# A change to a kernel

A Trainium2 kernel in raw Bass. Each change is traced through the code before it is run; then its result is given, and at the end why.

## The inputs

From the reference program:

~~~python
kernel_name = 'mk_flamingo_gated_d2_seqx_r8_46c3a9'
~~~

The reference program's inputs, by name, type and shape:

~~~text
x: float32 [16, 128, 256]
ctx_2048: float32 [16, 128, 256]
mask_Bx1x2048_fk1: float32 [16, 1, 256]
g_xattn: float32 [2]
g_ffn: float32 [2]
L0_xattn_Wq: float32 [128, 128]
L0_xattn_bq: float32 [128]
L0_xattn_Wk: float32 [128, 128]
L0_xattn_bk: float32 [128]
L0_xattn_Wv: float32 [128, 128]
L0_xattn_bv: float32 [128]
L0_ffn_gate_w: float32 [1024, 256]
L0_ffn_gate_b: float32 [1024]
L0_ffn_val_w: float32 [1024, 256]
L0_ffn_val_b: float32 [1024]
L0_ffn_out_w: float32 [256, 1024]
L0_ffn_out_b: float32 [256]
L1_xattn_q_w: float32 [256, 2048]
L1_xattn_q_b: float32 [2048]
L1_xattn_k_w: float32 [256, 2048]
L1_xattn_k_b: float32 [2048]
L1_xattn_v_w: float32 [256, 2048]
L1_xattn_v_b: float32 [2048]
L1_xattn_ki_w: float32 [256, 2048]
L1_xattn_ki_b: float32 [2048]
L1_xattn_vi_w: float32 [256, 2048]
L1_xattn_vi_b: float32 [2048]
L1_xattn_o_w: float32 [2048, 256]
L1_xattn_o_b: float32 [256]
L1_xattn_nq_s: float32 [2048]
L1_xattn_nkt_s: float32 [2048]
L1_xattn_nki_s: float32 [2048]
L1_ffn_positions: int32 [2, 128]
L1_ffn_ln1_w: float32 [256]
L1_ffn_ln2_w: float32 [256]
L1_ffn_q_w: float32 [3072, 256]
L1_ffn_kv_w: float32 [4160, 256]
L1_ffn_o_w: float32 [256, 2048]
L1_ffn_gate_w: float32 [16, 256]
L1_ffn_w1: float32 [16, 352, 256]
L1_ffn_w2: float32 [16, 256, 176]
L1_ffn_sh_gu_w: float32 [704, 256]
L1_ffn_sh_down_w: float32 [256, 352]
~~~

## The kernel

This version passes the check below. Parts that the changes do not touch are left out, as marked.

~~~python
import numpy as np
from contextlib import ExitStack
import concourse.bass as bass
from concourse import mybir
from concourse.bass import ds
F32 = mybir.dt.float32
F32R = mybir.dt.float32r
BF16 = mybir.dt.bfloat16
ALU = mybir.AluOpType
ACT = mybir.ActivationFunctionType
AX = mybir.AxisListType
P = 128
BATCHES, TOKENS, DIM = 16, 128, 256
KT = DIM // P
NEG = 1.0e6
A_HEADS, A_HD = 16, 8
A_SLOTS = 4
A_TILES = A_HEADS // A_SLOTS
A_ROWS = P // A_SLOTS
A_ROOT = float(A_HD) ** 0.5
# ... lines 21 to 33 left out
    def sem(self, name):
        self.sems.append(self.nc.alloc_semaphore(f"{self.tag}_{name}"))
        return self.sems[-1]
def after(eng, sem, value):
    if not (isinstance(value, int) and value <= 0):
        eng.wait_ge(sem, value)
# ... lines 40 to 51 left out
    x = stack.enter_context(nc.sbuf_tensor("x_sb", [P, BATCHES, DIM], F32))
# ... lines 53 to 62 left out
A_LAG = 24
A_BUFS = 4
# ... lines 65 to 72 left out
        self.ld_w = s.sem("ld_wk"), s.sem("ld_wq")
# ... lines 74 to 89 left out
def attend_channels(nc, res, io, gate, work):
    x_sb, ident = res["x"], res["ident"]
    with ExitStack() as stack:
# ... lines 93 to 95 left out
        wraw = s.sb("wraw", [P, 2 * 512 + P])
        wh = s.sb("wh", [P, 2 * 512 + P], F32R)
        wl = s.sb("wl", [P, 2 * 512 + P], F32R)
# ... lines 99 to 103 left out
        ecst = s.sb("ecst", [4 * BATCHES, 2])
# ... lines 105 to 123 left out
        ks = s.sb("ks", [P, A_BUFS, A_TILES, DIM], F32R)
# ... lines 125 to 127 left out
        PR = 8
        prob = s.sb("prob", [P, PR, 2, DIM])
        early = prob[0:4, :, :, :].rearrange("p a t n -> p (a t n)")
        braw, bhi = early[:, 0:1152], early[:, 1152:2304].bitcast(F32R)
# ... lines 132 to 134 left out
        add = s.sb("add", [P, DIM])
        S1_BANKS = 3
        proj = [s.ps(f"proj{k}", [P, 2, DIM]) for k in range(2)]
        s1 = [s.ps(f"s1_{k}", [P, 2, DIM]) for k in range(S1_BANKS)]
        s2 = [s.ps(f"s2_{k}", [P, 2, DIM]) for k in range(2)]
        out = s.ps("out", [P, 2, DIM])
        ld_w, ld_b, ld_e, ld_g = s.sem("ld_w"), s.sem("ld_b"), s.sem("ld_e"), s.sem("ld_g")
        ld_x, ld_c, ld_m = ([s.sem(f"{n}{k}") for k in range(2)] for n in ("ld_x", "ld_c", "ld_m"))
        w_hi, w_lo, b_hi, b_ext = s.sem("w_hi"), s.sem("w_lo"), s.sem("b_hi"), s.sem("b_ext")
# ... lines 144 to 151 left out
        q_hi, k_hi, v_ready = s.sem("q_hi"), s.sem("k_hi"), s.sem("v_ready")
        q_stack, k_stack = s.sem("q_stack"), s.sem("k_stack")
        s1_psum, max_ready = s.sem("s1_psum"), s.sem("max_ready")
        mT_psum, mT_ready = s.sem("mT_psum"), s.sem("mT_ready")
        m_in = [s.sem(f"m_in{p}") for p in range(2)]
        s2_psum, prob_ready = s.sem("s2_psum"), s.sem("prob_ready")
# ... lines 158 to 162 left out
        U = A_HEADS
        ALL = BATCHES * U
        FIRST = 4
        SLOTS = range(-U, ALL + 4 * U)
        def unit1(t):
            return divmod(t, U) if 0 <= t < ALL else None
        def unit2(t):
            return divmod(t - A_LAG, U) if 0 <= t - A_LAG < ALL else None
        def built(t):
            return t // U + 1 if t // U + 1 < BATCHES else None
# ... lines 173 to 183 stand in the diff
            return b if (t - A_LAG - 30) % U == 0 and 0 <= b < BATCHES else None
        def prepared(t):
# ... lines 186 to 192 stand in the diff
            return (5 * b + ORDER.index(f"{kind}{part}")) % 2
        def freed(eng, b, kind, part):
            k = 5 * b + ORDER.index(f"{kind}{part}") - 2
            if k < 0:
                return
            pb, i = divmod(k, 5)
            if i < 2:
                eng.wait_ge(q_stack, 2 * pb + i + 1)
            elif i < 4:
                eng.wait_ge(k_stack, 2 * pb + i - 1)
            else:
                eng.wait_ge(v_ready, pb + 1)
        def s1_use(b, u):
            return (U + 1) * b + u + (1 if u >= 2 else 0)
        def s1_free(eng, use):
# ... lines 208 to 212 left out
            else:
                eng.wait_ge(max_ready, min(U * b + (i if i < 2 else i - 1) + 1, ALL))
# ... lines 215 to 219 left out
        with nc.Block() as block:
            @block.sync
            def _(sp):
                lo, rest = slice(0, FIRST), slice(FIRST, BATCHES)
                sp.dma_start(x_sb[:, lo, :], io["x"][lo].rearrange("b p n -> p b n")).then_inc(ld_x[0], 16)
                sp.dma_start(wraw[:, 0:512], io["a_wq4"]).then_inc(ld_w, 16)
                sp.dma_start(wraw[:, 512:1024], io["a_wk4"]).then_inc(ld_w, 16)
# ... lines 227 to 238 stand in the diff
                def maxima(b):
                    sp.wait_ge(mT_ready, b + 1)
                    for r in range(A_SLOTS):
                        row = A_ROWS * r + 27
                        sp.dma_start(qs[row:row + 1, b % A_BUFS, :, :].bitcast(F32),
# ... lines 244 to 269 left out
            def _(pool):
# ... lines 271 to 273 left out
                def centre_x(b):
                    pool.wait_ge(ld_m[b >= FIRST], 16)
# ... lines 276 to 278 left out
                def centre_c(b):
                    pool.wait_ge(ld_m[b >= FIRST], 16)
                    pool.wait_ge(ld_c[b >= FIRST], 16)
# ... lines 282 to 310 left out
                pool.tensor_tensor(rstd[:, 0:FIRST], var[:, 0:FIRST], half[:, 0:FIRST], ALU.pow).then_inc(rstd_ready, 1)
# ... lines 312 to 317 left out
                for t in SLOTS:
# ... lines 319 to 325 left out
                    if t == REST_POW:
                        pool.wait_ge(var_ready, 2)
                        pool.tensor_tensor(rstd[:, FIRST:BATCHES], var[:, FIRST:BATCHES], half[:, FIRST:BATCHES], ALU.pow)\
                            .then_inc(rstd_ready, 1)
                    if closed(t) is not None and closed(t) < BATCHES - 1:
                        close(closed(t))
            @block.scalar
# ... lines 333 to 349 stand in the diff
                    act.activation(xn[:, b % 2, :], x_sb[:, b, :], ACT.Identity, scale=rstd[:, b:b + 1],
                                   bias=nbias[:, b:b + 1]).then_inc(xn_ready, 1)
# ... lines 352 to 356 left out
                def round_piece(b, kind, part):
# ... lines 358 to 361 left out
                    else:
                        act.wait_ge(q_stack, 2 * b + part + 1)
                    act.activation(hi[:, part, :, :], proj[bank_of(b, kind, part)][:, :, :], ACT.Copy).then_inc(hi_s, 1)
                def read_v(b):
# ... lines 366 to 368 left out
                    act.activation(vT[:, b % A_BUFS, :, :, 0:A_HD],
                                   proj[bank_of(b, "v", 0)][:, :, 0:P].rearrange("p t (h d) -> p t h d", h=A_HEADS),
                                   ACT.Copy).then_inc(v_ready, 1)
                def read_maxima(b):
# ... lines 373 to 376 left out
                    act.activation(mT[:, b % 2, :], s1[use % S1_BANKS][0:A_HEADS, 0, :], ACT.Copy, scale=-1.0)\
                        .then_inc(mT_ready, 1)
                def gated_mask(b):
                    act.wait_ge(ld_m[b >= FIRST], 16)
                    after(act, x_done, 3 * (b - 2) + 2)
                    act.activation(tgm[:, b % 2, :], tm[:, b, :], ACT.Copy, scale=tg[:, 0:1]).then_inc(tgm_ready, 1)
                def exponential(w):
                    if w % A_SLOTS == 0:
                        after(act, out_psum, w // A_SLOTS + 1 - PR // A_SLOTS)
# ... lines 386 to 392 stand in the diff
                    if half == 0 and b >= 2:
                        act.wait_ge(sent[b % 2], 128 * (b // 2))
                    act.activation(osb[:, b % 2, 2 * half:2 * half + 2, :], out[:, :, :], ACT.Copy)\
# ... lines 396 to 420 left out
            def _(pe):
                def project(b, kind, part, j):
                    psum_s, k = (q_psum, 0) if kind == "q" else (k_psum, 1)
                    h, l = ((xh, xl), (ch, cl))[k]
                    if j == 0:
                        freed(pe, b, kind, part)
                        pe.wait_ge((xl_ready, cl_ready)[k], b + 1)
                        if b == 0 and k == 0 and part == 0:
                            pe.wait_ge(w_lo, 1)
# ... lines 430 to 451 left out
                def first(b, u, t):
                    j, r = divmod(u, A_SLOTS)
                    rows = slice(A_ROWS * r, A_ROWS * r + A_ROWS)
                    use = s1_use(b, u)
                    if t == 0:
                        if u % 8 == 0:
                            pe.wait_ge(q_stack, 2 * b + u // 8 + 1)
                            pe.wait_ge(k_stack, 2 * b + u // 8 + 1)
# ... lines 460 to 464 left out
                def second(b, v, t):
                    j, r = v // A_SLOTS, (v + 2) % A_SLOTS
                    rows = slice(A_ROWS * r, A_ROWS * r + A_ROWS)
                    w = U * b + v
# ... lines 469 to 476 stand in the diff
                def turn_maxima(b):
                    use = (U + 1) * (b + 1) + 2
                    pe.wait_ge(max_ready, U * (b + 1))
                    s1_free(pe, use)
                    for t in range(2):
                        mm = pe.transpose(s1[use % S1_BANKS][0:A_HEADS, 0, P * t:P * t + P], mx[:, b % 2, t, :], ident[:, :])
                    mm.then_inc(mT_psum, 1)
                def weigh(b, j):
                    pe.wait_ge(prob_ready, U * b + A_SLOTS * (j + 1))
                    if j == 0:
                        pe.wait_ge(v_ready, b + 1)
# ... lines 488 to 498 left out
                def turn_over(bank, count):
                    for n in range(count):
                        pe.matmul(bank, ident[:, :], ident[:, :], start=True, stop=True)
                turn_over(out[:, 0, 0:P], WARM)
                for t in SLOTS:
# ... lines 504 to 513 left out
                    u, b = t % U, built(t)
                    if b is not None:
                        if u in (0, 4, 8, 12):
                            project(b, *PIECES[u], 0)
# ... lines 518 to 533 stand in the diff
                    for n in range(a, b):
                        dve.bn_stats(stats[:, n, :], x_sb[:, n, :]).then_inc(ln_own, 1)
                def condense(a, b, base):
# ... lines 537 to 541 left out
                def mean_bias(a, b, k):
                    dve.wait_ge(rstd_ready, k + 1)
                    dve.scalar_tensor_tensor(nbias[:, a:b], mv[:, a:b, 0], -1.0, rstd[:, a:b], ALU.mult, ALU.mult)\
# ... lines 545 to 565 stand in the diff
                    hi_s, stack_s, k = (q_hi, q_stack, 0) if kind == "q" else (k_hi, k_stack, 1)
                    t = (qs, ks)[k]
                    dve.wait_ge(hi_s, 2 * b + part + 1)
                    after(dve, s2_psum, U * (b - A_BUFS + 1))
                    dve.scalar_tensor_tensor(t[:, b % A_BUFS, 2 * part:2 * part + 2, :], hi[:, part, :, :].bitcast(F32),
                                             cst[:, k:k + 1], proj[bank_of(b, kind, part)][:, :, :],
                                             ALU.mult, ALU.add).then_inc(stack_s, 1)
                def take_max(b, u):
                    dve.wait_ge(s1_psum, U * b + u + 1)
# ... lines 575 to 594 left out
                for t in SLOTS:
# ... lines 596 to 600 left out
                    if t < 0 and u % 4 == 2:
                        n = FIRST + 3 * (u // 4)
                        dve.wait_ge(ld_x[1], 16)
# ... lines 604 to 615 left out
def bit_linear_ffn(nc, res, gate_w, val_w, out_w, bias, bias_part, out_b, gate, blank_rows, work):
    x_sb, ident = res["x"], res["ident"]
    HID = 4 * DIM
    HT = HID // P
    HALF = HID // 2
    FIRST = 4
    POOLED = 4
    with ExitStack() as stack:
        s = Scope(nc, stack, "b")
        raw = s.sb("raw", [P, 3, KT * HID])
# ... lines 626 to 628 left out
        braw = s.sb("braw", [3, 2, HID])
# ... lines 630 to 678 left out
        ld_w = [s.sem(f"ld_w{k}") for k in range(3)]
        ld_b, ld_s = s.sem("ld_b"), s.sem("ld_s")
# ... lines 681 to 702 left out
        with nc.Block() as block:
            @block.sync
            def _(sp):
# ... lines 706 to 719 left out
                slots, results, fill, filled = blank_rows
# ... lines 721 to 1105 left out
GB = 4
GROUPS = BATCHES // GB
QUADS = HEADS // 4
GT = GB * TOKENS
UNITS = GROUPS * 4
def prepare_tokens(nc, x_sb, ident, xn, xTh, xTl, eps, weight=None, centre=False, fetch=None, saved=None):
# ... lines 1112 to 1118 left out
        wb = s.sb("wb", [P, DIM])
# ... lines 1120 to 1205 left out
        FIRST = 4
        SPAN = 4 * TOKENS
        raw, rkb = work.turned_context(), work.key_rows()
# ... lines 1209 to 1224 left out
        ld_c, ld_b = loads
# ... lines 1226 to 1377 left out
                def mean_bias(k, a, b):
                    dve.wait_ge(rstd_ready, k + 1)
                    dve.scalar_tensor_tensor(nbias[:, a:b], mv[:, a:b, 0], -1.0, rstd[:, a:b], ALU.mult, ALU.mult)\
                        .then_inc(nbias_ready, 1)
# ... lines 1382 to 1469 left out
def attend_tokens(nc, tag, x_sb, ident, q_parts, kv_parts, first, cols, gate, rowmul, rqs, nrqs, spare=None):
    normed = cols is not None
    QC = 4 * HD
    with ExitStack() as stack:
# ... lines 1474 to 1483 left out
        if spare is None:
            prob = s.sb("prob", [P, 2, GB, TOKENS])
            pT = s.sb("turned", [P, 2, GB, TOKENS])
        else:
            prob, pT = (spare[:, 2 * GT * k:2 * GT * k + 2 * GT].rearrange("p (n b t) -> p n b t", n=2, b=GB)
# ... lines 1489 to 1507 left out
        ld_o, ld_b = s.sem("ld_o"), s.sem("ld_b")
# ... lines 1509 to 1513 left out
        v_psum, v_ready = s.sem("v_psum"), s.sem("v_ready")
        s_psum, s_read, mx_ready, nb_ready = (s.sem(n) for n in ("s_psum", "s_read", "mx_ready", "nb_ready"))
        exp_ready, rsum_ready, prob_ready = (s.sem(n) for n in ("exp_ready", "rsum_ready", "prob_ready"))
# ... lines 1517 to 1533 left out
        with nc.Block() as block:
# ... lines 1535 to 1561 left out
            def _(act):
# ... lines 1563 to 1585 left out
                def copy_k(t, h):
# ... lines 1587 to 1589 left out
                    if normed:
                        ins = act.activation(o, i_, ACT.Identity, bias=bqk[:, 1, h:h + 1])
                    else:
                        ins = act.activation(o, i_, ACT.Copy)
                    ins.then_inc(k_ready, 1)
                def exponentials(t, k):
                    g_, p = k // 4, k % 2
                    act.wait_ge(nb_ready, t + 1)
                    for b in range(GB):
                        r = GB * g_ + b
                        ins = act.activation(prob[:, p, b, :], prob[:, p, b, :], ACT.Exp, bias=nb[:, p, b:b + 1],
                                             scale=rqs[:, r:r + 1], accum_out=sums[:, p, b:b + 1])
# ... lines 1602 to 1606 left out
                def round_oT(t, k):
                    act.wait_ge(oT_psum, t + 1)
                    after(act, acc_psum, t - 1)
                    if normed:
                        ins = act.activation(oT_h[:, k % 2, :, :], oT_ps[:, :, :], ACT.Identity,
                                             bias=bv[:, k % 4:k % 4 + 1])
                    else:
                        ins = act.activation(oT_h[:, k % 2, :, :], oT_ps[:, :, :], ACT.Copy)
# ... lines 1615 to 1757 left out
            def _(dve):
# ... lines 1759 to 1765 left out
                def scale_k(i, h):
# ... lines 1767 to 1769 left out
                    for n in range(2):
                        for kt in range(KT):
                            ins = dve.tensor_tensor(raw_qk[:, 1, kt, c], raw_qk[:, 1, kt, c], knorm[:, n, c], ALU.mult)
# ... lines 1773 to 1777 left out
                def split_qk(i, h):
                    dve.wait_ge(wqk_hi, i * 4 + h + 1)
                    c = slice(HD * h, HD * h + HD)
                    for kt in range(KT):
                        ins = dve.tensor_tensor(wqkv_l[:, 0:2, kt, c], raw_qk[:, :, kt, c],
# ... lines 1783 to 1798 left out
                def copy_q(t, h):
                    dve.wait_ge(qk_psum, 2 * t + 1)
                    after(dve, s_psum, t - 1)
                    if normed:
                        ins = dve.tensor_scalar(qk[:, h % 2, 0, :], qk_ps[0][:, :], bqk[:, 0, h:h + 1], None, ALU.add)
                    else:
                        ins = dve.tensor_copy(qk[:, h % 2, 0, :], qk_ps[0][:, :])
# ... lines 1806 to 1825 left out
                def rest_oT(t, k):
                    dve.wait_ge(oT_hi, t + 1)
                    o, i_, hi = oT_l[:, k % 2, :, :], oT_ps[:, :, :], oT_h[:, k % 2, :, :].bitcast(F32)
                    if normed:
                        ins = dve.scalar_tensor_tensor(o, i_, bv[:, k % 4:k % 4 + 1], hi, ALU.add, ALU.subtract)
                    else:
                        ins = dve.tensor_tensor(o, i_, hi, ALU.subtract)
# ... lines 1833 to 1860 left out
                if normed:
                    dve.wait_ge(ld_b, 32)
# ... lines 1863 to 1875 left out
                dve.wait_ge(x_added, GROUPS * QUADS)
def text_free_attention(nc, res, work, ctx_in, w, cols, key_norm, out_b, gate):
    x_sb, ident = res["x"], res["ident"]
    with ExitStack() as stack:
# ... lines 1880 to 1886 left out
        first = QuadWeights(nc, stack, "cw", w, key_norm)
        with ExitStack() as inner:
# ... lines 1889 to 1893 left out
            loads = ld_c, ld_b = i.sem("ld_c"), i.sem("ld_b")
            def fetch(sp):
                sp.dma_start(ctx_sb[:, :, 0:DIM], ctx_in.rearrange("b p n -> p b n")).then_inc(ld_c, 16)
                sp.dma_start(ob[:, :], out_b.broadcast_to([P, DIM])).then_inc(ld_b, 16)
                sp.dma_start(g[:, :], gate.broadcast_to([P, 1])).then_inc(ld_b, 16)
# ... lines 1899 to 1902 left out
EXPERTS, EXPERT_HID, SHARED_HID, TOPK = 16, 176, 352, 4
QHD = 192
PAIRS_ALL = BATCHES * TOKENS * TOPK
# ... lines 1906 to 1912 stand in the diff
D_COLS = 2 * DIM
EARLY, SHARED, BEFORE = 5, 9, 12
# ... lines 1915 to 1917 left out
TABLE = 80
PLANE = BATCHES * TOKENS
PLANES = 4
Y_BUFS = 4
class ExpertWeights:
    def __init__(self, nc, stack, w, w2):
# ... lines 1924 to 1926 left out
        self.raw = s.sb("raw", [P, RAW_BUFS, W_COLS])
# ... lines 1928 to 1930 left out
        self.rows = s.sb("rows", [P, X_OWN, ROW])
        self.loose = s.sb("loose", [P, X_LOOSE * ROW])
# ... lines 1933 to 1936 left out
        self.ld_e = [s.sem(f"ld_e{k}") for k in range(RAW_BUFS)]
        self.w_hi, self.w_lo = s.sem("w_hi"), s.sem("w_lo")
    def load(self, sp, e):
        sp.dma_start(self.raw[:, e % RAW_BUFS, :], self.w[e]).then_inc(self.ld_e[e % RAW_BUFS], 16)
# ... lines 1941 to 1949 left out
    def fetched(self, eng, t):
        eng.wait_ge(self.x_in[t % X_SEMS], 16 * (t // X_SEMS + 1))
# ... lines 1952 to 1956 left out
    def split_hi(self, act, big, e):
        act.wait_ge(self.ld_e[e % RAW_BUFS], 16 * (e // RAW_BUFS + 1))
        act.activation(big[:, 2 * W_COLS * e:2 * W_COLS * e + W_COLS], self.raw[:, e % RAW_BUFS, :], ACT.Copy)\
           .then_inc(self.w_hi, 1)
    def split_lo(self, dve, big, e):
        c = 2 * W_COLS * e
        dve.wait_ge(self.w_hi, e + 1)
        dve.tensor_tensor(big[:, c + W_COLS:c + 2 * W_COLS], self.raw[:, e % RAW_BUFS, :],
                          big[:, c:c + W_COLS].bitcast(F32), ALU.subtract).then_inc(self.w_lo, 1)
def sort_and_share(nc, x_sb, ident, first, big, ln2, gate_w, gu_w, down_w, consts, gate, slots, filled):
    PAD = EXPERTS + 4
    DEEP = 8
# ... lines 1969 to 1984 left out
    with ExitStack() as stack:
        s = Scope(nc, stack, "e")
        cons = s.sb("cons", [P, P + BATCHES * TOPK])
        steps = s.sb("steps", [P, EXPERTS * EXPERTS + 3 * TABLE + P])
        g = s.sb("g", [P, 1])
        wb = s.sb("wb", [P, DIM])
# ... lines 1991 to 1998 left out
        rows = first.rows
# ... lines 2000 to 2013 left out
        stairs = s.sb("stairs", [P, EXPERTS, EXPERTS])
        ends = s.sb("ends", [P, EXPERTS])
        base = s.sb("base", [P, EXPERTS])
        place = sh
        first4 = s.sb("first4", [P, BATCHES, 8])
        tile_of = s.sb("tile_of", [P, BATCHES, TOPK])
        lane_of = s.sb("lane_of", [P, BATCHES, TOPK])
# ... lines 2021 to 2026 stand in the diff
        silu = first.loose[:, names_end:names_end + 2 * GT].rearrange("p (a t) -> p a t", a=2)
        hid = silu
# ... lines 2029 to 2041 left out
        consts_set, own, shifted, exp_ready = s.sem("consts_set"), s.sem("own"), s.sem("shifted"), s.sem("exp_ready")
        tanh_ready, tri_ready, chosen_ready = s.sem("tanh_ready"), s.sem("tri_ready"), s.sem("chosen_ready")
# ... lines 2044 to 2049 stand in the diff
        table_own = s.sem("table_own")
        FREED = {n: -(-((n + 1 - EARLY) * 2 * W_COLS) // (2 * KT * GT)) for n in range(EARLY, SHARED)}
        SPLIT_HI = {6: 5, 7: 6, 9: 7, 10: 8}
# ... lines 2053 to 2055 left out
        with nc.Block() as block:
            @block.sync
            def _(sp):
                sp.dma_start(wb[:, :], ln2.broadcast_to([P, DIM])).then_inc(ld_n, 16)
                sp.dma_start(raw_g[:, :, :], gate_w).then_inc(ld_g, 16)
                sp.dma_start(cons[:, :], consts[:, 0:P + BATCHES * TOPK]).then_inc(ld_c, 16)
                sp.dma_start(steps[:, :], consts[:, P + BATCHES * TOPK:]).then_inc(ld_c, 16)
                sp.dma_start(g[:, :], gate.broadcast_to([P, 1])).then_inc(ld_t, 16)
                sp.dma_start(raw_gu[:, :], gu_w).then_inc(ld_s, 16)
                sp.dma_start(raw_d[:, :], down_w).then_inc(ld_s, 16)
                for n in range(RAW_BUFS):
                    first.load(sp, n)
# ... lines 2068 to 2074 stand in the diff
                    first.load(sp, n)
            @block.gpsimd
            def _(pool):
# ... lines 2078 to 2181 left out
            def _(act):
# ... lines 2183 to 2186 left out
                    act.activation(silu[r, t % 2, :], g_ps[t % 2][r, :], ACT.Silu).then_inc(silu_ready, 1)
                def round_hid(t):
                    r = slice(0, width(t % SH_TILES))
# ... lines 2190 to 2195 stand in the diff
                    act.wait_ge(turned_psum, m + 1)
                    act.activation(xTh[m // PG][:, :, 2 * P * (m % PG):2 * P * (m % PG) + 2 * P],
                                   turned[m % 4][:, :, :, :].rearrange("p k b t -> p k (b t)"), ACT.Copy).then_inc(x_hi, 1)
                act.wait_ge(ld_s, 32)
                act.activation(gu_hf, raw_gu[:, :], ACT.Copy).then_inc(sh_hi, 1)
                act.activation(d_hf, raw_d[:, :], ACT.Copy).then_inc(sh_hi, 1)
                act.wait_ge(ld_c, 32)
                act.activation(tri[:, :], cons[:, 0:P], ACT.Copy).then_inc(tri_ready, 1)
                act.wait_ge(shifted, 1)
                act.activation(e[:, :, 0:EXPERTS], sh[:, :, :], ACT.Exp).then_inc(exp_ready, 1)
                act.wait_ge(ld_t, 16)
                act.activation(first.tg[:, :], g[:, :], ACT.Tanh).then_inc(tanh_ready, 1)
                for n in range(EARLY):
# ... lines 2209 to 2216 stand in the diff
                round_hid(UNITS_S - 1)
                act.wait_ge(u_psum, UNITS_S)
                for n in range(SHARED, BEFORE):
                    first.split_hi(act, big, n)
# ... lines 2221 to 2224 left out
            def _(dve):
                links = [0]
                def chained(ins):
                    links[0] += 1
                    ins.then_inc(own, 1)
# ... lines 2230 to 2233 left out
                def rest_x(m):
                    dve.wait_ge(x_hi, m + 1)
                    cols = slice(2 * P * (m % PG), 2 * P * (m % PG) + 2 * P)
                    dve.tensor_tensor(xTl[m // PG][:, :, cols], turned[m % 4][:, :, :, :].rearrange("p k b t -> p k (b t)"),
                                      xTh[m // PG][:, :, cols].bitcast(F32), ALU.subtract).then_inc(x_lo, 1)
# ... lines 2239 to 2254 left out
                times = steps[:, squared:squared + TABLE]
# ... lines 2256 to 2298 left out
                dve.tensor_tensor(d_lf, raw_d[:, :], d_hf.bitcast(F32), ALU.subtract).then_inc(sh_lo, 1)
# ... lines 2300 to 2303 left out
                dve.tensor_tensor(sh[:, :, :], logits[:, :, :], mx[:, :].unsqueeze(2).broadcast_to([P, BATCHES, EXPERTS]),
                                  ALU.subtract).then_inc(shifted, 1)
                dve.wait_ge(exp_ready, 1)
                dve.wait_ge(consts_set, 4)
                for b in range(BATCHES):
                    ins = dve.max(top[:, b, :], e[:, b, 0:EXPERTS])
# ... lines 2310 to 2312 left out
                for b in range(BATCHES):
                    ins = dve.match_replace(rep[:, b, :], top[:, b, :], e[:, b, :], -2.0)
# ... lines 2315 to 2339 left out
                for b in range(BATCHES):
                    ins = dve.max(first4[:, b, :], place[:, b, :])
                chained(ins)
                chained(dve.tensor_scalar(tile_of[:, :, :], first4[:, :, 0:TOPK], 1.0 / P, -64.5 / P, ALU.mult, ALU.add))
                chained(dve.tensor_scalar(tile_of[:, :, :], tile_of[:, :, :], ROUND, None, ALU.add))
                chained(dve.tensor_scalar(tile_of[:, :, :], tile_of[:, :, :], ROUND, None, ALU.subtract))
                chained(dve.scalar_tensor_tensor(lane_of[:, :, :], tile_of[:, :, :], -float(P), first4[:, :, 0:TOPK],
                                                 ALU.mult, ALU.add))
                def locate(b):
# ... lines 2349 to 2358 stand in the diff
                                              ALU.mult, ALU.add))
                    chained(dve.tensor_scalar(wanted[:, 0, :], wanted[:, 0, :], 0.0, None, ALU.max))
                    chained(dve.tensor_scalar(wanted[:, 1, :], wanted[:, 0, :], 1.0 / PLANE, -(PLANE / 2 + 0.5) / PLANE,
# ... lines 2362 to 2396 left out
                dve.wait_ge(x_added, GROUPS)
def routed_experts(nc, x_sb, ident, first, big, before, slots, results, out):
    D_BUFS = 8
    with ExitStack() as stack:
# ... lines 2401 to 2406 left out
        hT = s.sb("hTs", [HALF_HID, 2, 2, P])
        ysb = s.sb("ysb", [P, Y_BUFS, DIM])
# ... lines 2409 to 2418 stand in the diff
        y_ps = [s.ps(f"y{k}", [P, 512]) for k in range(2)]
        sent = [s.sem(f"sent{k}") for k in range(Y_BUFS)]
# ... lines 2421 to 2426 left out
        planes_in = [s.sem(f"planes_in{n}_{k}") for n in range(GROUPS) for k in range(PLANES)]
        added, stored = s.sem("added"), s.sem("stored")
# ... lines 2429 to 2432 left out
        def rows_by(t):
            return min(NT, X_AHEAD + (t + 1) * (NT - X_AHEAD) // (NT - X_SEMS - 1))
        def all_sent(eng):
            for k in range(Y_BUFS):
# ... lines 2437 to 2443 stand in the diff
            def _(sp):
                def store(n):
                    b = slice(GB * n, GB * n + GB)
                    sp.wait_ge(added, PLANES * (n + 1))
                    sp.dma_start(out[b].rearrange("b p n -> p b n"), x_sb[:, b, :]).then_inc(stored, 16)
                for g_ in range(GROUPS):
                    after(sp, x_kept, g_)
                    sp.dma_start(x0[:, :, :], before[GB * g_:GB * g_ + GB].rearrange("b p n -> p b n")).then_inc(ld_x0, 16)
# ... lines 2452 to 2463 stand in the diff
                for t in range(X_EARLY, X_AHEAD):
                    first.gather(pool, slots, t, X_SEMS)
                for t in range(NT):
                    pool.wait_ge(y_copied, t + 1)
                    pool.indirect_dma_start(results[:, :], bass.IndirectOffsetOnAxis(first.dest[:, t:t + 1], 0),
# ... lines 2469 to 2474 left out
            def _(act):
# ... lines 2476 to 2479 left out
                def copy_y(t):
                    act.wait_ge(y_psum, t + 1)
                    after(act, sent[t % Y_BUFS], 16 * (t // Y_BUFS))
                    act.activation(ysb[:, t % Y_BUFS, :], y_ps[t % 2][:, 0:DIM], ACT.Copy).then_inc(y_copied, 1)
                def copy_h(t):
                    act.wait_ge(hT_psum, t + 1)
                    after(act, y_psum, t - 1)
                    act.activation(hT[:, t % 2, :, :], hT_ps[t % 2][0:HALF_HID, 0:2, :], ACT.Copy).then_inc(hT_ready, 1)
                def round_x(t):
                    act.wait_ge(xT_psum, t + 1)
                    after(act, gu_psum, t - 1)
                    act.activation(xh[:, t % 2, :, :], xT_ps[t % 2][:, 0:KT, :], ACT.Copy).then_inc(x_hi, 1)
                for i in range(-2, NT + 2):
# ... lines 2493 to 2497 left out
                        copy_h(i - 1)
                    if 0 <= i + 2 < NT:
# ... lines 2500 to 2506 stand in the diff
            def _(pe):
                def turn_x(t):
# ... lines 2509 to 2559 left out
            def _(dve):
# ... lines 2561 to 2573 left out
                def rest_x(t):
                    dve.wait_ge(x_hi, t + 1)
                    dve.tensor_tensor(xl[:, t % 2, :, :], xT_ps[t % 2][:, 0:KT, :], xh[:, t % 2, :, :].bitcast(F32),
                                      ALU.subtract).then_inc(x_lo, 1)
# ... lines 2578 to 2591 left out
                dve.wait_ge(x_kept, GROUPS)
                for n in range(GROUPS):
                    b = slice(GB * n, GB * n + GB)
# ... lines 2595 to 2601 stand in the diff
    scale = float(QHD) ** -0.5
    with ExitStack() as inner:
        s = Scope(nc, inner, "d0")
        xTh = s.sb("xTh", [P, KT, BATCHES * TOKENS], F32R)
        xTl = s.sb("xTl", [P, KT, BATCHES * TOKENS], F32R)
        s1 = Scope(nc, inner, "d1")
# ... lines 2608 to 2610 left out
        saved, blank = s1.sem("saved"), s1.sem("blank")
        with nc.Block() as block:
# ... lines 2613 to 2616 left out
            def _(pool):
                pool.memset(causal[:, :, :], 0.0).then_inc(blank, 1)
                pool.memset(rqs[:, :], scale).then_inc(blank, 1)
                pool.memset(nrqs[:, :], -scale).then_inc(blank, 1)
# ... lines 2621 to 2629 left out
    with ExitStack() as middle:
        m = Scope(nc, middle, "w")
        big = m.sb("all", [P, EXPERTS * 2 * W_COLS], F32R)
        first = ExpertWeights(nc, middle, expert_w, expert_d)
        sort_and_share(nc, x_sb, ident, first, big, ln2, gate_w, gu_w, down_w, consts, gate, slots, filled)
        routed_experts(nc, x_sb, ident, first, big, before, slots, results, out)
def gated_layers(nc, io, out):
    with ExitStack() as stack:
# ... lines 2638 to 2640 left out
        slots = nc.dram_tensor("token_rows", (1 + BATCHES * TOKENS, ROW), F32, kind="Internal").ap()
        results = nc.dram_tensor("slot_results", (PLANES * PLANE + Y_BUFS * P, DIM), F32, kind="Internal").ap()
# ... lines 2643 to 2652 left out
def lay_out(inputs):
# ... lines 2654 to 2668 left out
    rows = np.zeros((4, 2, A_TILES * A_SLOTS, A_ROWS), np.float32)
# ... lines 2670 to 2713 left out
    out["d_expert_d"] = w2.transpose(0, 2, 1).reshape(EXPERTS, 2, HALF_HID, DIM).transpose(2, 0, 1, 3)\
        .reshape(HALF_HID, EXPERTS * D_COLS)
    out["d_gu_w"] = sh.reshape(2, SHARED_HID, KT, P).transpose(3, 0, 2, 1).reshape(P, -1)
    down = np.zeros((SH_TILES * SH_ROWS, DIM), sd.dtype)
    down[:SHARED_HID] = sd.T
# ... lines 2719 to 2725 stand in the diff
                            np.arange(TABLE, dtype=np.float32), lane + 1])
    out["d_consts"] = np.concatenate([below, label, np.tile(steps, (P, 1)),
                                      -1 - spill, spill], 1).astype(np.float32)
    out["d_fill"] = np.zeros((Y_BUFS * P, ROW), np.float32)
    return {n: np.ascontiguousarray(v) for n, v in out.items()}
def kernel(**inputs):
# ... lines 2732 to 2735 left out
    io = {n: nc.dram_tensor(f"in_{n}", a.shape, mybir.dt.from_np(a.dtype), kind="ExternalInput").ap()
# ... lines 2737 to 2741 left out
~~~

## The check

Each version is built for the chip and then run in the instruction-level simulator with its race detector on. The run must end, and the outputs must be finite and agree with the reference within bounds. A version can fail by a data race, a semaphore race, a deadlock, NaN or inf, wrong values, a read of memory that it has not written, or a refusal by the build. The simulator fills memory that was never written with NaN and refuses most reads of bytes that still belong to an earlier tile.

## Change 1, to the kernel above

~~~diff
--- before.py
+++ after.py
@@ -173,11 +173,18 @@
         def turned(t):
             b = t // U - 1
             return b if t % U == 1 and 0 <= b < BATCHES else None
+        LAST = ALL + 2 - A_LAG
+        late = s2 + s1
+        def s2_bank(w):
+            return s2[w % 2] if w < LAST else late[(w - LAST + LAST % 2) % len(late)]
+        SLOW = LAST // A_SLOTS * A_SLOTS
         def weighed(t):
             w = t - A_LAG - 2
+            if w >= SLOW:
+                w = w - 2 if w >= SLOW + 2 else -1
             return (w // U, w % U // A_SLOTS) if 0 <= w < ALL and w % A_SLOTS == A_SLOTS - 1 else None
         def copied(t):
-            b, rest = divmod(t - A_LAG - 10, U)
+            b, rest = divmod(t - A_LAG - (12 if t > ALL + 6 else 10), U)
             return (b, rest // 8) if rest % 8 == 0 and 0 <= b < BATCHES else None
         def closed(t):
             b = (t - A_LAG - 30) // U
@@ -186,7 +193,7 @@
             b = t // U + 2
             return b if 2 <= b < BATCHES else None
         PIECES = {0: ("q", 0), 4: ("q", 1), 8: ("k", 0), 12: ("k", 1), 14: ("v", 0)}
-        WARM = 48
+        WARM = 40
         REST_POW, REST_BIAS = 12, 20
         ORDER = ("q0", "q1", "k0", "k1", "v0")
         def bank_of(b, kind, part):
@@ -227,12 +234,12 @@
                 sp.dma_start(wraw[:, 1024:1152], io["a_wv"]).then_inc(ld_w, 16)
                 sp.dma_start(cst[:, :], io["a_consts"]).then_inc(ld_w, 16)
                 sp.dma_start(g[:, :], gate.broadcast_to([P, 1])).then_inc(ld_g, 16)
-                sp.dma_start(x_sb[:, rest, :], io["x"][rest].rearrange("b p n -> p b n")).then_inc(ld_x[1], 16)
                 sp.wait_ge(m_parts, 1)
                 sp.wait_ge(blank_ext, 2)
                 for k in range(4):
                     sp.dma_start(mext[k:k + 1, :].rearrange("o (b n) -> o b n", n=DIM).bitcast(F32),
                                  mparts[BATCHES * k:BATCHES * k + BATCHES, :].bitcast(F32)).then_inc(m_ext, 16)
+                sp.dma_start(x_sb[:, rest, :], io["x"][rest].rearrange("b p n -> p b n")).then_inc(ld_x[1], 16)
                 sp.dma_start(ctx_sb[:, rest, :], io["ctx"][rest].rearrange("b p n -> p b n")).then_inc(ld_c[1], 16)
                 sp.dma_start(tm[:, rest, :].rearrange("p b n -> p (b n)"),
                              io["mask"][:, FIRST * DIM:].broadcast_to([P, (BATCHES - FIRST) * DIM])).then_inc(ld_m[1], 16)
@@ -333,17 +340,17 @@
             def _(act):
                 lo = slice(0, FIRST)
                 act.dma_start(mraw[:, :], io["mask4"]).then_inc(ld_e, 16)
-                act.dma_start(ecst[:, :], io["a_econsts"]).then_inc(ld_b, 16)
+                act.dma_start(ecst[:, :], io["a_econsts"]).then_inc(ld_e, 16)
+                act.dma_start(braw[:, :], io["a_bias"]).then_inc(ld_b, 16)
                 act.dma_start(tm[:, lo, :].rearrange("p b n -> p (b n)"),
                               io["mask"][:, 0:FIRST * DIM].broadcast_to([P, FIRST * DIM])).then_inc(ld_m[0], 16)
                 act.dma_start(ctx_sb[:, lo, :], io["ctx"][lo].rearrange("b p n -> p b n")).then_inc(ld_c[0], 16)
-                act.dma_start(braw[:, :], io["a_bias"]).then_inc(ld_b, 16)
-                act.wait_ge(ld_e, 16)
+                act.wait_ge(ld_e, 32)
                 act.activation(mhi[:, :], mraw[:, :], ACT.Copy).then_inc(m_hi, 1)
-                act.wait_ge(ld_b, 32)
-                act.activation(bhi[:, :], braw[:, :], ACT.Copy).then_inc(b_hi, 1)
                 act.wait_ge(ld_w, 16 * 4)
                 act.activation(wh[:, :], wraw[:, :], ACT.Copy).then_inc(w_hi, 1)
+                act.wait_ge(ld_b, 16)
+                act.activation(bhi[:, :], braw[:, :], ACT.Copy).then_inc(b_hi, 1)
                 def normal_x(b):
                     act.wait_ge(nbias_ready, 2 if b >= FIRST else 1)
                     after(act, xm_ready, b - 1)
@@ -386,7 +393,7 @@
                     if w == 0:
                         act.wait_ge(b_ext, 1)
                     act.wait_ge(s2_psum, w + 1)
-                    act.activation(prob[:, w % PR, :, :], s2[w % 2][:, :, :], ACT.Exp, scale=1.0 / A_ROOT)\
+                    act.activation(prob[:, w % PR, :, :], s2_bank(w)[:, :, :], ACT.Exp, scale=1.0 / A_ROOT)\
                         .then_inc(prob_ready, 1)
                 def copy_out(b, half):
                     act.wait_ge(out_psum, A_TILES * b + 2 * half + 2)
@@ -469,8 +476,13 @@
                     if t == 0:
                         if v == 0:
                             pe.wait_ge(m_in[b % 2], 64 * (b // 2 + 1))
-                        after(pe, prob_ready, w - 1)
-                    mm = pe.matmul(s2[w % 2][:, t, :], ks[rows, b % A_BUFS, j, P * t:P * t + P],
+                        if w < LAST + 2:
+                            after(pe, prob_ready, w - 1)
+                        elif w < LAST + len(late):
+                            pe.wait_ge(mT_ready, BATCHES)
+                        else:
+                            pe.wait_ge(prob_ready, w - len(late) + 1)
+                    mm = pe.matmul(s2_bank(w)[:, t, :], ks[rows, b % A_BUFS, j, P * t:P * t + P],
                                    qs[rows, b % A_BUFS, j, :], start=True, stop=True)
                     if t == 1:
                         mm.then_inc(s2_psum, 1)
@@ -518,16 +530,6 @@
                             project(b, *PIECES[u], 1)
                         if u == 14:
                             project_v(b)
-                    if t < 0 and u % 4:
-                        turn_over(out[:, 0, 0:P], 1)
-                    if 0 <= t < A_LAG:
-                        turn_over(out[:, 0, 0:P], 1 + (t + 1) % 2)
-                    if t == ALL:
-                        pe.wait_ge(q_stack, 2 * BATCHES)
-                        pe.wait_ge(k_stack, 2 * BATCHES)
-                        pe.wait_ge(v_ready, BATCHES)
-                    if ALL <= t < ALL + A_LAG and t % 2 == 0:
-                        turn_over(proj[0][:, 0, 0:P], 1)
             @block.vector
             def _(dve):
                 def measure(a, b):
@@ -545,21 +547,21 @@
                         .then_inc(nbias_ready, 1)
                 dve.memset(vT[:, :, :, :, :], 0.0).then_inc(vT_blank, 1)
                 dve.wait_ge(m_hi, 1)
-                dve.wait_ge(ld_e, 16)
-                dve.wait_ge(ld_b, 32)
+                dve.wait_ge(ld_e, 32)
                 dve.scalar_tensor_tensor(mparts[:, :], mhi[:, :].bitcast(F32), ecst[:, 1:2], mraw[:, :],
                                          ALU.mult, ALU.add).then_inc(m_parts, 1)
                 dve.wait_ge(ld_x[0], 16)
                 measure(0, FIRST)
                 condense(0, FIRST, 0)
+                dve.wait_ge(w_hi, 1)
+                dve.wait_ge(ld_w, 16 * 4)
+                dve.tensor_tensor(wl[:, :], wraw[:, :], wh[:, :].bitcast(F32), ALU.subtract).then_inc(w_lo, 1)
+                mean_bias(0, FIRST, 0)
                 dve.wait_ge(b_hi, 1)
+                dve.wait_ge(ld_b, 16)
                 dve.wait_ge(blank_ext, 2)
                 dve.scalar_tensor_tensor(bext[0:4, :], bhi[:, :].bitcast(F32), ecst[0:4, 0:1], braw[:, :],
                                          ALU.mult, ALU.add).then_inc(b_ext, 1)
-                mean_bias(0, FIRST, 0)
-                dve.wait_ge(w_hi, 1)
-                dve.wait_ge(ld_w, 16 * 4)
-                dve.tensor_tensor(wl[:, :], wraw[:, :], wh[:, :].bitcast(F32), ALU.subtract).then_inc(w_lo, 1)
                 dve.wait_ge(vT_blank, 1)
                 dve.memset(vT[:, :, :, :, A_HD:2 * A_HD], 1.0).then_inc(ones_set, 1)
                 def stack_piece(b, kind, part):
@@ -1906,7 +1908,7 @@
 SLOT_TILES = PAIRS_ALL // P + EXPERTS - 1
 ROW = DIM + EXPERTS
 X_OWN, X_LOOSE = BATCHES, 16
-X_EARLY, X_AHEAD, X_BUFS = 28, 36, 44
+X_EARLY, X_AHEAD, X_BUFS = 24, 34, 44
 X_SEMS = 8
 HALF_HID = EXPERT_HID // 2
 W_COLS = KT * 2 * EXPERT_HID
@@ -2021,6 +2023,8 @@
         lanes_end, names_end = DEEP * TOPK * P // 2, DEEP * TOPK * (P + TABLE) // 2
         in_lane = first.loose[:, 0:lanes_end].bitcast(BF16).rearrange("p (n k c) -> p n k c", n=DEEP, k=TOPK)
         named = first.loose[:, lanes_end:names_end].bitcast(BF16).rearrange("p (n k c) -> p n k c", n=DEEP, k=TOPK)
+        in_tile = [a.bitcast(BF16)[:, 0:TOPK * TABLE].rearrange("p (k c) -> p k c", k=TOPK)
+                   for a in (wb[:, :], stairs[:, :, :].rearrange("p a b -> p (a b)"))]
         wanted = sel[:, :, :].rearrange("p b e -> p (b e)")[:, 0:2 * TABLE].rearrange("p (v c) -> p v c", v=2)
         passed = s.sb("passed", [P, TABLE, EXPERTS + 1], BF16)
         owner = s.sb("owner", [1, TABLE])
@@ -2044,6 +2048,7 @@
         c_psum, n_psum = s.sem("c_psum"), s.sem("n_psum")
         meta_ready, sh_hi, sh_lo = s.sem("meta_ready"), s.sem("sh_hi"), s.sem("sh_lo")
         lane_ready, named_ready = s.sem("lane_ready"), s.sem("named_ready")
+        tile_ready = s.sem("tile_ready")
         found_psum, ids_ready, rows_stored = s.sem("found_psum"), s.sem("ids_ready"), s.sem("rows_stored")
         g_psum, u_psum, silu_ready, hid_ready = s.sem("g_psum"), s.sem("u_psum"), s.sem("silu_ready"), s.sem("hid_ready")
         hid_hi, hid_lo, acc_psum, x_added = s.sem("hid_hi"), s.sem("hid_lo"), s.sem("acc_psum"), s.sem("x_added")
@@ -2068,7 +2073,8 @@
                 sp.dma_start(first.down[:, :], first.w2).then_inc(first.ld_d, 16)
                 sp.wait_ge(meta_ready, 1)
                 sp.wait_ge(xn_ready, BATCHES)
-                sp.dma_start(slots[1:1 + BATCHES * TOKENS, :].rearrange("(b p) c -> p b c", p=P), rows[:, :, :])\
+                sp.dma_start(slots[1:1 + BATCHES * TOKENS, :].rearrange("(g p b) c -> p g b c", g=GROUPS, b=GB),
+                             rows[:, :, :].rearrange("p (g b) c -> p g b c", b=GB))\
                     .then_inc(rows_stored, 16)
                 for n in range(RAW_BUFS, EXPERTS):
                     sp.wait_ge(first.w_lo, n - RAW_BUFS + 1)
@@ -2190,6 +2196,13 @@
                     act.wait_ge(hid_ready, t + 1)
                     after(act, acc_psum, t - 1)
                     act.activation(hid_h[r, t % 2, :], hid[r, t % 2, :], ACT.Copy).then_inc(hid_hi, 1)
+                def name(b):
+                    act.wait_ge(tile_ready, b + 1)
+                    after(act, found_psum, b - DEEP + 1)
+                    for k in range(TOPK):
+                        c = P + b + BATCHES * k
+                        ins = act.activation(named[:, b % DEEP, k, :], in_tile[b % 2][:, k, :], ACT.Copy, scale=cons[:, c:c + 1])
+                    ins.then_inc(named_ready, 1)
                 act.wait_ge(ld_g, 16)
                 act.activation(gw[:, :, 0, :], raw_g[:, :, :], ACT.Copy).then_inc(gw_hi, 1)
                 for m in range(PAIRS):
@@ -2209,8 +2222,14 @@
                     first.split_hi(act, big, n)
                 for t in range(UNITS_S):
                     gates(t)
+                    if t < GROUPS:
+                        name(GB * t)
+                        name(GB * t + 1)
                     if t >= 1:
                         round_hid(t - 1)
+                    if t < GROUPS:
+                        name(GB * t + 2)
+                        name(GB * t + 3)
                     if t in SPLIT_HI:
                         act.wait_ge(u_psum, SH_TILES * FREED[SPLIT_HI[t]])
                         first.split_hi(act, big, SPLIT_HI[t])
@@ -2349,10 +2368,9 @@
                     after(dve, found_psum, b - DEEP + 1)
                     dve.tensor_tensor(in_lane[:, b % DEEP, :, :], lane_of[:, b, :].unsqueeze(2).broadcast_to([P, TOPK, P]),
                                       lanes.unsqueeze(1).broadcast_to([P, TOPK, P]), ALU.is_equal).then_inc(lane_ready, 1)
-                    for k in range(TOPK):
-                        ins = dve.tensor_scalar(named[:, b % DEEP, k, :], times, tile_of[:, b, k:k + 1], cons[:, P + b + BATCHES * k:][:, 0:1],
-                                                ALU.is_equal, ALU.mult)
-                    ins.then_inc(named_ready, 1)
+                    after(dve, named_ready, b - 1)
+                    dve.tensor_tensor(in_tile[b % 2], tile_of[:, b, :].unsqueeze(2).broadcast_to([P, TOPK, TABLE]),
+                                      times.unsqueeze(1).broadcast_to([P, TOPK, TABLE]), ALU.is_equal).then_inc(tile_ready, 1)
                 def identify():
                     dve.wait_ge(found_psum, BATCHES)
                     chained(dve.tensor_scalar(wanted[:, 0, :], f_ps.bitcast(mybir.dt.int32), 2.0 ** -16, 1.0 - LABEL,
@@ -2409,10 +2427,8 @@
         weighed = s.sb("weighed", [P, 2, EXPERTS])
         wd = s.sb("wd", [P, D_BUFS])
         x0 = s.sb("x0", [P, GB, DIM])
-        worn = [x0[:, :, :].rearrange("p b c -> p (b c)")]
-        worn += [first.loose[:, GB * DIM * k:GB * DIM * (k + 1)] for k in range(4)]
-        worn += [first.raw[:, :, :].rearrange("p b c -> p (b c)")[:, GB * DIM * k:GB * DIM * (k + 1)] for k in range(3)]
-        pl = [a.rearrange("p (b c) -> p b c", b=GB) for a in worn]
+        pl = [big[:, GB * DIM * k:GB * DIM * (k + 1)].bitcast(F32).rearrange("p (b c) -> p b c", b=GB)
+              for k in range(GROUPS * PLANES)]
         xT_ps = [s.ps(f"xT{k}", [P, 2 * KT, P]) for k in range(2)]
         gu_ps = [s.ps(f"gu{k}", [P, 512]) for k in range(2)]
         hT_ps = [s.ps(f"hT{k}", [P, 4, P]) for k in range(2)]
@@ -2437,7 +2453,7 @@
                 eng.wait_ge(sent[k], 16 * len(range(k, NT, Y_BUFS)))
         def load_plane(eng, n, k):
             a = PLANE * k + GT * n
-            eng.dma_start(pl[PLANES * (n % 2) + k], results[a:a + GT, :].rearrange("(b p) c -> p b c", p=P))\
+            eng.dma_start(pl[PLANES * n + k], results[a:a + GT, :].rearrange("(p b) c -> p b c", b=GB))\
                .then_inc(planes_in[PLANES * n + k], 16)
         with nc.Block() as block:
             @block.sync
@@ -2452,12 +2468,10 @@
                 all_sent(sp)
                 sp.wait_ge(x_kept, GROUPS)
                 for n in range(GROUPS):
-                    after(sp, added, PLANES * (n - 1))
                     load_plane(sp, n, 0)
                     load_plane(sp, n, 1)
-                    if n >= 1:
-                        store(n - 1)
-                store(GROUPS - 1)
+                for n in range(GROUPS):
+                    store(n)
                 sp.wait_ge(stored, 16 * GROUPS)
             @block.gpsimd
             def _(pool):
@@ -2500,7 +2514,6 @@
                         round_x(i + 2)
                 all_sent(act)
                 for n in range(GROUPS):
-                    after(act, added, PLANES * (n - 1))
                     load_plane(act, n, 2)
                     load_plane(act, n, 3)
             @block.tensor
@@ -2595,7 +2608,7 @@
                     for k in range(PLANES):
                         dve.wait_ge(planes_in[PLANES * n + k], 16)
                         after(dve, added, PLANES * n + k)
-                        dve.tensor_tensor(x_sb[:, b, :], x_sb[:, b, :], pl[PLANES * (n % 2) + k], ALU.add).then_inc(added, 1)
+                        dve.tensor_tensor(x_sb[:, b, :], x_sb[:, b, :], pl[PLANES * n + k], ALU.add).then_inc(added, 1)
 def expert_layer(nc, res, w, ln1, gate_w, ln2, gu_w, down_w, expert_w, expert_d, consts, slots, results, filled, gate, out):
     x_sb, ident = res["x"], res["ident"]
     before = nc.dram_tensor("x_before", (BATCHES, TOKENS, DIM), F32, kind="Internal").ap()
@@ -2719,7 +2732,9 @@
     out["d_down_w"] = down.reshape(SH_TILES, SH_ROWS, DIM).transpose(1, 0, 2).reshape(SH_ROWS, -1)
     lane = np.arange(P, dtype=np.float32)
     below = (lane[:, None] < lane[None, :]).astype(np.float32)
-    label = (2.0 ** np.arange(BATCHES * TOPK))[None, :] * (1 + lane[:, None] / P)
+    k_, b_, l_ = np.meshgrid(np.arange(TOPK), np.arange(BATCHES), np.arange(P), indexing="ij")
+    place = PLANE * k_ + GT * (b_ // GB) + GB * l_ + b_ % GB
+    label = (2.0 ** (place // P) * (1 + place % P / P)).reshape(BATCHES * TOPK, P).T
     tiles = np.arange(TABLE)
     spill = PLANES * PLANE + P * (tiles % Y_BUFS)[None, :] + lane[:, None]
     steps = np.concatenate([np.tril(np.ones((EXPERTS, EXPERTS), np.float32)).ravel(),
~~~

### Trace

1. The hunks in diff order.
 - Slot functions: `LAST`, `late = s2 + s1`, `s2_bank`, `SLOW`; `weighed` and `copied` shift near the end.
 - `WARM` 48 to 40.
 - Sync queue: the `x_sb[:, rest]` load (`ld_x[1]`) moves behind the `m_ext` loads.
 - Scalar preamble: `ecst` counts on `ld_e` (32), `braw` alone on `ld_b` (16); `wh` precedes `bhi`.
 - `exponential` reads `s2_bank(w)`; `second` writes it under new waits.
 - PE: filler `turn_over` calls and three waits at `t == ALL` removed.
 - Vector preamble: `wl` and `mean_bias` precede `bext`.
 - `X_EARLY, X_AHEAD` 28, 36 to 24, 34.
 - `in_tile` over `wb` and `stairs`; semaphore `tile_ready`; `name(b)` on scalar.
 - `slots` store layout, `load_plane` layout and `place` labels.
 - `pl` becomes 16 planes in `big`; loads lose the `added` waits.

2. PSUM rotation. `ALL` = 256, so `LAST` = 258 - 24 = 234 and `LAST % 2` = 0. Units 234 to 239 use s2[0], s2[1], s1[0], s1[1], s1[2], s2[0]. Units 234 and 235 keep `prob_ready >= w - 1`, so unit w-2 has been read from the same bank. Unit 239 waits for `prob_ready >= 235`, so unit 234 has been read. Unit 255 maps to late[21 % 5] = s2[1], last used by 250, and waits for 251, which covers it.

3. Is s1 free for units 236 to 238? Unit 236 is issued at t = 260. The last `first` is at t = 255, and `turned` gives b = 15 at t = 257. `turn_maxima(15)` waits for `max_ready >= 256`, so the vector engine has finished every score bank. The scalar engine's last read ends with `mT_ready` 16, and `pe.wait_ge(mT_ready, BATCHES)` demands it. No engine touches s1 later, so no bank collision of the kind the Trainium skill's PSUM page describes. The scalar position of `read_maxima(15)` is left out; unit 240 needs its result through `m_in` anyway, and the scalar engine cannot need unit 236 before about slot 260.

4. `weighed`. At t = 257, w = 231 gives its group. `SLOW` = 232; at t = 258 and 259 w is -1, hence None. At t = 260 w becomes 232; 235 falls at t = 263, 239 at 267, 255 at 283, inside `SLOTS` (to 319). No group is lost or repeated.

5. `copied`. Up to t = 262 the offset is 34: t = 258 gives 224, batch 14 half 0. From t = 263 the offset is 36: 268, 276 and 284 give 232, 240, 248. t = 266 gives 230, no event. All four halves occur once, each one slot after its second group (257, 267, 275, 283). `closed` for b = 14 is t = 278, after 268.

6. Can the later groups deadlock the `prob` ring of 8? `exponential(w)` with w % 4 == 0 needs `out_psum >= w // 4 - 1`. For w = 248 that is 61, the group ending at 243, issued at PE slot 271, before `second(248)` at 272. That group reuses `out` after the copy of (14, 1), at scalar slot 268, ahead of exponential 248. `second(w)` needs exponential w-5, whose ring need ends at or before unit w-10, weighed by slot w+18. No cycle appears.

7. Removed PE block. The `t == ALL` waits protected only filler writes into `proj[0]`, which go too. Real weighing still waits for `v_ready` and `prob_ready`, and `first` for `q_stack` and `k_stack`. The `out` fillers were overwritten before use. Closed.

8. Preamble. `ld_e` gets 16 + 16 and both readers wait for 32, the full sum, so the shared-semaphore trap on the skill's DMA page does not arise. `ecst` for `bext` is covered by the vector engine's earlier `wait_ge(ld_e, 32)`. `ld_b` totals 16 and both printed waits ask 16. Other users of these two are not printed.

9. Preamble order. Scalar: `mhi`, `wh`, `bhi`. Vector: `mparts`, statistics, `wl` (needs `w_hi`), `mean_bias` (needs `rstd` from the pool), `bext` (needs `b_hi`). Scalar reaches `b_hi` without a vector result. The sync queue waits for `m_parts`, produced before the vector engine needs `ld_x[1]`. `braw` lies in `prob`; `exponential(0)` waits for `b_ext`. No cycle.

10. `in_tile` bytes: 4 × 80 bf16 = 640 bytes; `wb` and `stairs` hold 1024 bytes per partition each. `wb` holds the norm weight, needed until every token is normalised; routing statistics cover all tokens before `tile_of` exists, so its reads precede. The lines reading `stairs` are left out; its place in the count chain is before `locate`. Does a second write overtake scalar reading? `locate(b)` waits for `named_ready >= b - 1`, so `name(b-2)` is complete. For b = 2 that is 1, correct. `tile_of` reads are behind `chained` writes.

11. `name(b)`: `tile_ready >= b + 1` covers the input, and `found_psum >= b - 7` frees the ring slot of 8. Output is bf16 in SBUF with a `[P, 1]` fp32 scale, legal on the scalar engine. Sixteen names arise from t = 0 to 3, and each raises `named_ready` once, as before.

12. Deadlock between `locate` and `name`? If the vector engine runs four locates of group t before it finishes `hid` of t-1, `locate(4t+3)` needs `named_ready` 4t+2, that is `name(4t+1)`. That call stands before `round_hid(t - 1)`, which is what needs `hid_ready`. The two-and-two split therefore accepts either order. The exact vector and PE schedules are left out.

13. Labels. place = 2048k + 512(b//4) + 4l + b%4, in 0..8191. `place // P` is at most 63, and `1 + (place % P)/P` has seven mantissa bits, exact in bf16. The array has order (k, b, l), reshaped to (64, 128) and transposed, so column 16k + b matches `c = P + b + BATCHES * k`. Bits over 2^16 are 128(e + 127) + m, so the decode still returns place + 1; an empty slot clamps to 0.

14. Do store and read agree? `slots` row 1 + 512g + 4p + b matches place mod 2048 plus 1. `load_plane` reads row 2048k + 512n + 4p + b, the same place. Both layouts and the labels changed together. Partitions stay in dim 0 of the SBUF side.

15. Planes in `big`. `W_COLS` = 704, so `big` has 22528 columns; sixteen planes take 16384, ending inside expert 11. Experts below `BEFORE` = 12 are split in the previous block, so no late split writes there. Both loaders call `all_sent`; every send follows `y_copied`, which follows the last `y_psum`, after PE's weight reads. Thus the overwrite is ordered. Each plane has its own buffer and semaphore `planes_in[4n + k]`, so dropping `added` leaves no reuse hazard. The adds still chain through `added`, and `store(n)` waits for 4(n + 1).

16. Gathers. `NT` = 64 + 15 = 79. `rows_by(0)` = 34, `rows_by(40)` = 34 + 41·45//70 = 60, `rows_by(69)` = 79. At t = 69 the newest tile, 78, reuses the buffer of tile 34, long copied. Early gathers shrink to 24 and `range(24, 34)` continues without a gap. No SBUF tensor is added, and one semaphore is.

17. Weighing. No printed line gives a fault. The riskiest accesses are the late score writes into s1, closed by `pe.wait_ge(mT_ready, BATCHES)`, and the plane loads into `big`, closed by `all_sent`. What remains is the unprinted order around `locate`, `stairs` and `ld_b`. The forecast is a pass.

Verdict before the run: it passes the check (chance of passing: 83 in 100).

### Result

The version passed the check. It also gave the right result on a Trainium2 chip.

## Why change 1 passed

A near version failed with a data race:

~~~text
PsumBankConflict: PSUM bank conflict (core 0): Activation READ(a_out) and the earlier PE WRITE(a_out) both use PSUM bank 7, partitions 0-31, and nothing orders them: the earlier instruction is PE instruction #2167 and engine Activation is only synchronized with PE instructions through #2158.
Prior Instruction I-4873 :  PE Matmult out=[dt.float32@a_out_set+256:[[512, 32], [1, 256]]] in=[dt.float32@a_prob_set+3328:[[4096, 128], [1, 256]], dt.float32@a_vT_set+2592:[[4096, 128], [1, 32]]] start_tensor_calc=False stop_tensor_calc=True tile_size=(128, 32) tile_position=(0, 0) 
[cut]
~~~

From that version to this one:

~~~diff
--- before.py
+++ after.py
@@ -182,8 +182,8 @@
             w = t - A_LAG - 2
             if w >= SLOW:
-                w -= 2
+                w = w - 2 if w >= SLOW + 2 else -1
             return (w // U, w % U // A_SLOTS) if 0 <= w < ALL and w % A_SLOTS == A_SLOTS - 1 else None
         def copied(t):
-            b, rest = divmod(t - A_LAG - 10, U)
+            b, rest = divmod(t - A_LAG - (12 if t > ALL + 6 else 10), U)
             return (b, rest // 8) if rest % 8 == 0 and 0 <= b < BATCHES else None
         def closed(t):
~~~

The tightest place is the jump in `weighed` from a lag of 2 to a lag of 4. `LAST` is 234 and `SLOW` is 232, so t = 257 gives w = 231, batch 14, group 1. The line `w = w - 2 if w >= SLOW + 2 else -1` makes t = 258 and 259 empty, and t = 260 resumes at 232.

The near version's bare `w -= 2` maps t = 259 back to 231, so the group is issued twice. `copied` gives (14, 0) at t = 258, and its wait, `A_TILES * b + 2 * half + 2` = 58, is already met by the first issue. The scalar engine may then read `out` while PE writes it again.

The message fits. `a_prob_set+3328` is slot 6, second half, and unit 230 uses slot 6. `a_vT_set+2592` lies in buffer 2, which is 14 % 4. `a_out+256` is the odd plane. PE #2167 lies past #2158, up to which the scalar engine is synchronized, so it is likely the second issue. The deciding rule is in the message and the skill's PSUM page: two engines on one bank and quadrant must be ordered.

The other differing line gives `copied` the offset 12 from t = 263, putting (14, 1) at t = 268, after its group at 267. No run isolates that line.

The trace in hindsight. The forecast was right. Step 4 decided it: it found the empty slots 258 and 259 and that "No group is lost or repeated", exactly what the near version breaks. Step 5 placed the copies at 258, 268, 276 and 284, which recounts correctly. Step 3's "about slot 260" for the scalar engine was a guess, because the place of `read_maxima(15)` is not printed. Step 13's decode to place + 1 rested on the unprinted value of `LABEL`; steps 10 and 12 leaned on unprinted orders. The pass settles these doubts for the checker, and the reported chip run gave the right result. The trace did not say that a repeated group would race the copy of `out`.

To carry over. When a software-pipelined slot function changes its lag partway through, list the slots on both sides of the jump and check that each group appears exactly once; a repeat rewrites a PSUM bank after the count its reader waits for is already met.
